# A change to a kernel

A Trainium2 kernel in raw Bass. Each change is traced through the code before it is run; then its result is given, and at the end why.

## The inputs

From the reference program:

~~~python
kernel_name = 'mk_hybrid_d1_jaxref_r8_364c13'
~~~

The reference program's inputs, by name, type and shape:

~~~text
L0_attn_a_x: float32 [4, 512, 512]
L0_attn_a_w1: float32 [512, 512]
L0_attn_a_w2: float32 [512, 512]
L0_attn_a_b2: float32 [512]
L0_attn_a_sparse_mask: float32 [512, 512]
L0_attn_b_Wqkv: float32 [512, 384]
L0_attn_b_bqkv: float32 [384]
L0_attn_b_Wo: float32 [128, 512]
L0_attn_b_bo: float32 [512]
L0_ffn_weight: float32 [512, 512]
L0_ffn_bias: float32 [512]
L0_ffn_centroids: float32 [64, 512]
L0_ffn_assignments: int32 [512]
~~~

## The kernel

This version passes the check below. Parts that the changes do not touch are left out, as marked.

~~~python
from contextlib import ExitStack
import concourse.bass as bass
from concourse import mybir
F32 = mybir.dt.float32
F32R = mybir.dt.float32r
I32 = mybir.dt.int32
ALU = mybir.AluOpType
ACT = mybir.ActivationFunctionType
AX = mybir.AxisListType
P = 128
NB, S, D = 4, 512, 512
TPB = S // P
NT = NB * TPB
KC = D // P
DH = D // 4
NC = 64
EPS = 1e-5
THRESHOLD = 0.01
INV_TEMPERATURE = 10.0
SCALE = float(DH) ** -0.5
T_BANKS = 4
M_BANKS = 4
FREED_BY_VECTOR = ("attn", "q", "k", "pv", "wo")
def schedule():
    o = []
    def step(*s):
        o.append(s)
    def transposed(what, b, t):
        step("T", what, b, t)
        step("lo", what, b, t)
    def residual(what, stage, b, t):
        step(what, "", b, t)
        step("stats", stage, b, t)
    for c in range(KC):
        step("T", "w2", 0, c)
        step("w1", "", 0, c)
        step("lo", "w2", 0, c)
    step("biases", "", 0, 0)
    for t in range(2):
        step("stats", 1, 0, t)
    for t in range(TPB):
        step("M", "attn", 0, t)
        step("mask_attn", "", 0, t)
        if t:
            step("split_attn", "", 0, t - 1)
            step("norm", 1, 0, t - 1)
        if t + 2 < TPB:
            step("stats", 1, 0, t + 2)
    step("T", "x1", 0, 0)
    step("split_attn", "", 0, TPB - 1)
    step("norm", 1, 0, TPB - 1)
    step("lo", "x1", 0, 0)
    for t in range(1, TPB):
        transposed("x1", 0, t)
    step("onehot", "", 0, 0)
    for t in range(TPB):
        step("T", "ffn", 0, t)
        if t:
            step("norm", 1, 1, t - 1)
        if t >= 2:
            step("T", "x1", 1, t - 2)
        step("M", "y1", 0, t)
        if t:
            residual("x1", 2, 0, t - 1)
        step("lo", "ffn", 0, t)
        if t >= 2:
            step("lo", "x1", 1, t - 2)
        step("stats", 1, 1, t)
        if t >= 2:
            step("norm", 2, 0, t - 2)
    transposed("cen", 0, 0)
    for b in range(1, NB):
        for t in range(TPB):
            jobs = []
            if b == 1 and t < 2:
                jobs.append(("x1", 1, t + 2))
            if b == 1 or t + 1 < TPB:
                jobs.append(("x2", b - 1, t + (b > 1)))
            for job in jobs:
                step("T", *job)
            step("M", "y1", b, t)
            if t:
                residual("x1", 2, b, t - 1)
            elif b == 1:
                residual("x1", 2, 0, TPB - 1)
            for job in jobs:
                step("lo", *job)
            if b == 1 and t == 0:
                step("norm", 1, 1, TPB - 1)
                step("norm", 2, 0, TPB - 2)
# ... lines 91 to 101 left out
        if b + 1 < NB:
            step("norm", 1, b + 1, TPB - 1)
            for t in range(TPB):
# ... lines 105 to 108 left out
                if t == 0:
                    step("norm", 2, b, TPB - 1)
                step("lo", "x1", b + 1, t)
                if t == TPB - 1:
                    step("lo", "x2", b, 0)
                if t == 0:
                    step("T", "tc2", b - 1, 0)
# ... lines 116 to 118 left out
    b = NB - 1
    step("T", "x2", b, 0)
    step("T", "x2", b, 1)
    step("norm", 2, b, TPB - 1)
    step("lo", "x2", b, 0)
    step("M", "dn2", b - 1, 0)
    step("lo", "x2", b, 1)
    step("T", "tc2", b - 1, 0)
    step("T", "x2", b, 2)
    step("T", "x2", b, 3)
    step("logit2", "", b - 1, 0)
    step("lo", "x2", b, 2)
    step("lo", "x2", b, 3)
    step("M", "dn2", b - 1, 1)
    for t in range(TPB):
        step("blend", 2, 0, t)
    step("prob2", "", b - 1, 0)
    last_batch_clusters(step, 2)
    residual("x2", 3, 0, 0)
    residual("x2", 3, 0, 1)
    step("norm", 3, 0, 0)
    residual("x2", 3, 0, 2)
    step("norm", 3, 0, 1)
    step("M", "dn2", b, TPB - 1)
    step("T", "x3", 0, 0)
    residual("x2", 3, 0, 3)
    step("norm", 3, 0, 2)
    step("T", "x3", 0, 1)
    step("lo", "x3", 0, 0)
    step("norm", 3, 0, 3)
    step("T", "x3", 0, 2)
    step("lo", "x3", 0, 1)
    blends = [("blend", 4, *divmod(n, TPB)) for n in range(NT - TPB)]
    step("early", "q", 0, 0)
    step("T", "x3", 0, 3)
    step("early", "k", 0, 0)
    step("early", "v", 0, 0)
    step("lo", "x3", 0, 2)
    step("lo", "x3", 0, 3)
    step("rows", "", 0, 0)
    for b in range(NB):
        step("M", "q", b, 0)
        if b:
            residual("x3", 4, b - 1, TPB - 1)
            step("norm", 4, b - 1, TPB - 2)
            transposed("x4", b - 1, 0)
        step("M", "k", b, 0)
        step("lo_q", "", b, 0)
        if b:
            step("norm", 4, b - 1, TPB - 1)
            transposed("x4", b - 1, 1)
        step("M", "v", b, 0)
        step("lo_k", "", b, 0)
        if b + 1 < NB:
            for t in range(TPB):
                step("bias_o", "", b, t)
                step("masked", "x2", b + 1, t)
        else:
            for t in range(TPB):
                step("bias_o", "", b, t)
        if b:
# ... lines 180 to 188 left out
        if b == NB - 1:
            for blend in blends[:TPB]:
                step(*blend)
        fill = [("dn4", b - 1, t) for t in range(TPB - 1)] if b else [("dn2", NB - 2, 2), ("dn2", NB - 2, 3)]
        if b == NB - 1:
            fill = fill[:2]
# ... lines 195 to 231 left out
        if b + 1 < NB:
            step("T", "x3", b + 1, 1)
            step("T", "x3", b + 1, 2)
            step("norm", 3, b + 1, TPB - 1)
            if b:
                step("M", "dn4", b - 1, TPB - 1)
        step("lo_o", "", b, 0)
        if b + 1 < NB:
            step("lo", "x3", b + 1, 1)
            step("lo", "x3", b + 1, 2)
            step("T", "x3", b + 1, TPB - 1)
        if b and b < NB - 1:
            step("prob4", "", b - 1, 0)
        for t in range(TPB):
            step("M", "wo", b, t)
        if b + 1 < NB:
            step("lo", "x3", b + 1, TPB - 1)
        for t in range(TPB - 1):
            residual("x3", 4, b, t)
            if t:
                step("norm", 4, b, t - 1)
    b = NB - 1
    step("M", "dn4", b - 1, 2)
    step("T", "x4", b, 0)
    residual("x3", 4, b, TPB - 1)
    step("norm", 4, b, TPB - 2)
    step("T", "x4", b, 1)
    step("lo", "x4", b, 0)
    step("norm", 4, b, TPB - 1)
    step("lo", "x4", b, 1)
    step("M", "dn4", b - 1, 3)
    step("T", "x4", b, 2)
    step("T", "x4", b, 3)
    for blend in blends[TPB:TPB + 2]:
        step(*blend)
    step("lo", "x4", b, 2)
    step("lo", "x4", b, 3)
    for blend in blends[TPB + 2:]:
        step(*blend)
    last_batch_clusters(step, 4)
    step("M", "dn4", b, TPB - 1)
    step("blend", 4, b, 0)
    for n in range(NT):
        if n in (NT - 6, NT - 4, NT - 2):
            step("blend", 4, b, (n - NT + 8) // 2)
        step("out", "", *divmod(n, TPB))
    return o
def last_batch_clusters(step, stage):
    b, dense = NB - 1, f"dn{stage}"
    if stage == 4:
        step("early", "cl4", b, 0)
    step("M", f"cl{stage}", b, 0)
    step("T", f"tc{stage}", b, 0)
    step(f"logit{stage}", "", b, 0)
    step("M", dense, b, 0)
    step("M", dense, b, 1)
    step(f"prob{stage}", "", b, 0)
    step(f"best{stage}", "", 0, 0)
    step(f"mask{stage}", "", 0, 0)
    step("M", dense, b, 2)
def program(nc, x_d, w1_d, w2_d, b2_d, sparse_d, wqkv_d, bqkv_d, wo_d, bo_d, ffn_d, fb_d, cen_d,
            assign_d, out_d):
    STEPS = schedule()
    T_AT = {}
    M_AT = {}
    for s in STEPS:
        if s[0] == "T":
            T_AT[s[1:]] = len(T_AT)
        if s[0] in ("best2", "best4"):
            T_AT[s[0], 0, 0] = len(T_AT)
        if s[0] in ("mask2", "mask4"):
            M_AT[s[0], 0, 0] = len(M_AT)
        if s[0] == "M":
            M_AT[s[1:]] = len(M_AT)
    M_JOBS = list(M_AT)
    STAT_AT = {s[1:]: n for n, s in enumerate([s for s in STEPS if s[0] == "stats"])}
    MASK_AT = {s[1:]: n for n, s in enumerate([s for s in STEPS if s[0] == "masked"])}
    BLEND_AT = {s[1:]: n for n, s in enumerate([s for s in STEPS if s[0] == "blend"])}
    BIAS_AT = {s[2:]: n for n, s in enumerate([s for s in STEPS if s[0] == "bias_o"])}
    NORM_AT = {s[1:]: n for n, s in enumerate([s for s in STEPS if s[0] == "norm"])}
    HI_JOBS = [j for j in T_AT if j[0] not in ("tc2", "tc4", "best2", "best4")]
    HI_AT = {j: n for n, j in enumerate(HI_JOBS)}
    SOFT = [(s[0][-1], s[2]) for s in STEPS if s[0] in ("logit2", "logit4")]
    assert list(T_AT.values()) == [T_AT[j] for j in [
        (s[1:] if s[0] == "lo" else ("tc" + s[0][-1], s[2], 0) if s[0] in ("logit2", "logit4") else (s[0], 0, 0))
        for s in STEPS if s[0] in ("lo", "logit2", "logit4", "best2", "best4")]]
    ctx = ExitStack()
    with ctx:
        def sb(name, shape, dt=F32):
            return ctx.enter_context(nc.sbuf_tensor(name, shape, dt))
        def sem(name):
            return ctx.enter_context(nc.semaphore(name))
        x_tok = sb("x_tok", [P, NT, D])
        y_tok = sb("y_tok", [P, NT, D])
        odd_hi = sb("odd_hi", [P, KC, S], F32R)
        odd_lo = sb("odd_lo", [P, KC, S], F32R)
# ... lines 328 to 331 left out
        w2_raw = sb("w2_raw", [P, KC, D])
        w1_raw = y_tok[:, KC:2 * KC, :]
        ffn_raw = w2_raw
        w1_hi, w1_lo = even_hi, even_lo
        w2t_hi = sb("w2t_hi", [P, KC, D], F32R)
        w2t_lo = sb("w2t_lo", [P, KC, D], F32R)
        pt_hi, pt_lo = w2t_hi, w2t_lo
        sparse = y_tok[:, NT - 2 * KC:NT - KC, :]
        attn_f = y_tok[:, NT - KC:NT, :]
        attn_hi = sb("attn_hi", [P, KC, D], F32R)
        attn_lo = sb("attn_lo", [P, KC, D], F32R)
# ... lines 343 to 372 left out
        csel1 = sb("csel1", [NC, 1])
        rows = sb("rows", [P, D])
        ident = sb("ident", [P, P])
        ones = sb("ones", [P, P], F32R)
        bias1 = sb("bias1", [P, D], F32R)
        bias2 = sb("bias2", [P, D], F32R)
        bias_raw = y_tok[0:33, 0:2, :]
        bqkv = sb("bqkv", [P, 3])
        bo = sb("bo", [P, D])
        half = sb("half", [P, 1])
        st = sb("st", [P, 2, 6])
        mv = sb("mv", [P, 4 * NT, 2])
        ve = sb("ve", [P, 4 * NT])
        rstd = sb("rstd", [P, 4 * NT])
        nbias = sb("nbias", [P, 4 * NT])
        mx = sb("mx", [P, NT])
        nmx = sb("nmx", [P, NT])
        den = sb("den", [P, NT])
        rden = sb("rden", [P, NT])
        cmx = sb("cmx", [P, TPB])
        csum = sb("csum", [P, TPB])
        crec = sb("crec", [P, TPB])
        qsel = sb("qsel", [P, 2, NT])
        t_bank = [ctx.enter_context(nc.psum_tensor(f"t_bank{i}", [P, 512], F32)) for i in range(T_BANKS)]
        m_bank = [ctx.enter_context(nc.psum_tensor(f"m_bank{i}", [P, 512], F32)) for i in range(M_BANKS)]
        ld = {k: sem("ld_" + k) for k in ("w2", "w1", "sparse", "x0", "x1", "x2", "x3", "ffn", "cen",
                                          "wqkv", "wo", "small", "rows", "bias")}
        consts = sem("consts")
        t_done = sem("t_done")
        t_hi = sem("t_hi")
        t_free = sem("t_free")
        m_done = sem("m_done")
        m_act = sem("m_act")
        m_dve = sem("m_dve")
        m_hi = sem("m_hi")
        stats_done = sem("stats_done")
        rstd_done = sem("rstd_done")
        norm_done = sem("norm_done")
        w1_hi_done = sem("w1_hi_done")
        w1_split = sem("w1_split")
        attn_hi_done = sem("attn_hi_done")
        attn_split = sem("attn_split")
        bias_hi = sem("bias_hi")
        bias_split = sem("bias_split")
        late_split = sem("late_split")
        x1_done = sem("x1_done")
        x2_done = sem("x2_done")
        out_done = sem("out_done")
        bo_added = sem("bo_added")
# ... lines 422 to 434 left out
        def m_freed(m):
            if M_JOBS[m][0] == "mask2":
                return rows_done, 1
            dve = M_JOBS[m][0] in FREED_BY_VECTOR
            n = sum((j[0] in FREED_BY_VECTOR) == dve and j[0] not in ("mask2", "mask4") for j in M_JOBS[:m + 1])
            return (m_dve if dve else m_act), n
        def feat(tensor, t):
            return tensor[:, :, t * P:(t + 1) * P]
        def clustered_in(b):
            return (odd_hi, odd_lo) if b == NB - 1 else (even_hi, even_lo)
        def f32(ap):
            return ap.bitcast(F32)
        def split_of(what, b, t):
            if what in ("x1", "x3"):
                return feat(odd_hi, t), feat(odd_lo, t)
            if what in ("x2", "x4"):
                hi, lo = clustered_in(b)
                return feat(hi, t), feat(lo, t)
            if what == "w2":
                return w2t_hi[:, t, :], w2t_lo[:, t, :]
            if what == "ffn":
                return ffn_hi[:, t, :], ffn_lo[:, t, :]
            if what == "cen":
                return cen_hl[:, :, 0:NC], cen_hl[:, :, NC:2 * NC]
            if what == "v":
                return v_hi, v_lo
            return feat(pt_hi, t), feat(pt_lo, t)
        def bank_view(what, bank):
            if what == "cen":
                return bank[:, 0:KC * NC].rearrange("p (k c) -> p k c", k=KC)
            if what in ("w2", "ffn", "v"):
                return bank[:, :]
            return bank[:, :].rearrange("p (k c) -> p k c", k=KC)
        block = ctx.enter_context(nc.Block())
        @block.sync
        def _(sp):
            rows_of = lambda d: d.rearrange("(c p) n -> p c n", p=P)
            def load_x(b):
                sp.dma_start(x_tok[:, b * TPB:(b + 1) * TPB, :], rows_of(x_d[b])).then_inc(ld[f"x{b}"], 16)
            sp.dma_start(w2_raw[:, :, :], rows_of(w2_d)).then_inc(ld["w2"], 16)
            sp.dma_start(w1_raw[:, :, :], rows_of(w1_d)).then_inc(ld["w1"], 16)
            load_x(0)
            sp.dma_start(sparse, rows_of(sparse_d)).then_inc(ld["sparse"], 16)
            sp.dma_start(cen_raw, cen_d).then_inc(ld["cen"], 16)
            sp.wait_ge(t_done, T_AT["w2", 0, KC - 1] + 1)
            sp.dma_start(ffn_raw[:, :, :], rows_of(ffn_d)).then_inc(ld["ffn"], 16)
            load_x(1)
            sp.wait_ge(attn_split, KC)
            sp.dma_start(wo_raw, wo_d).then_inc(ld["wo"], 16)
            sp.dma_start(wqkv_raw, rows_of(wqkv_d)).then_inc(ld["wqkv"], 16)
            load_x(2)
            load_x(3)
            outs = [b * TPB + t for kind, _, b, t in STEPS if kind == "out"]
            for at, n in enumerate(outs):
                sp.wait_ge(out_done, at + 1)
                sp.dma_start(out_d[n // TPB, (n % TPB) * P:(n % TPB + 1) * P, :], x_tok[:, n, :]).then_inc(stored, 16)
            sp.wait_ge(stored, 16 * NT)
        @block.gpsimd
        def _(pool):
            pchained = [0]
            def link(ins):
                pchained[0] += 1
                ins.then_inc(pchain, 1)
                pool.wait_ge(pchain, pchained[0])
            pool.memset(ident[:, :], 0.0).then_inc(pchain, 1)
# ... lines 500 to 504 left out
            pool.memset(f32(ones[:, :]), 1.0).then_inc(consts, 1)
            pool.memset(f32(bias1[:, :]), 0.0).then_inc(consts, 1)
            pool.memset(f32(bias2[:, :]), 0.0).then_inc(consts, 1)
            pool.memset(f32(csel[:, :]), 0.0).then_inc(consts, 1)
# ... lines 509 to 512 left out
            def split_late(part, c):
                if (part, c) == ("hi", 0):
                    pool.wait_ge(ld["wqkv"], 16)
                    pool.wait_ge(ld["wo"], 16)
                if (part, c) == ("lo", 0):
                    pool.wait_ge(late_split, KC + 1)
# ... lines 519 to 525 left out
            for kind, what, b, t in STEPS:
                n = b * TPB + t
                if kind == "stats":
# ... lines 529 to 533 left out
                    pool.tensor_scalar(nbias[:, i:i + 1], mv[:, i, 0:1], rstd[:, i:i + 1], -1.0, ALU.mult,
                                       ALU.mult).then_inc(rstd_done, 1)
                    if (what == 2 and b >= 1 or what == 1 and b >= 2) and pieces:
                        split_late(*pieces.pop(0))
                elif kind == "masked" and (what, b, t) in MASK_AT:
                    pool.wait_ge(rows_done, 1)
                    pool.wait_ge(*m_freed(M_AT["dn2", b, t]))
                    pool.tensor_tensor(y_tok[:, n, :], y_tok[:, n, :], rows[:, :], ALU.mult).then_inc(y_masked, 1)
                elif kind == "bias_o":
                    pool.wait_ge(norm_done, NORM_AT[3, b, t] + 1)
                    if n == 0:
                        pool.wait_ge(ld["bias"], 16)
                    pool.tensor_tensor(x_tok[:, n, :], x_tok[:, n, :], bo[:, :], ALU.add).then_inc(bo_added, 1)
        @block.scalar
        def _(act):
            act.dma_start(bias_raw[0:1, 0, :], b2_d.rearrange("(a n) -> a n", a=1)).then_inc(ld["rows"], 16)
            act.dma_start(bias_raw[32:33, 0, :], b2_d.rearrange("(a n) -> a n", a=1)).then_inc(ld["rows"], 16)
            act.dma_start(bias_raw[0:1, 1, :], fb_d.rearrange("(a n) -> a n", a=1)).then_inc(ld["rows"], 16)
            act.dma_start(bias_raw[32:33, 1, :], fb_d.rearrange("(a n) -> a n", a=1)).then_inc(ld["rows"], 16)
            act.dma_start(bqkv[:, :], bqkv_d.rearrange("(j p) -> p j", p=P),
                          allow_slow_non_contiguous=True).then_inc(ld["small"], 16)
            act.dma_start(assign, assign_d.rearrange("(a n) -> a n", a=1).broadcast_to([P, D])).then_inc(ld["small"], 16)
            act.dma_start(bo[:, :], bo_d.rearrange("(a n) -> a n", a=1).broadcast_to([P, D])).then_inc(ld["bias"], 16)
            for kind, what, b, t in STEPS:
                n = b * TPB + t
                if kind == "biases":
                    act.wait_ge(ld["rows"], 64)
                    act.wait_ge(consts, 8)
                    for j, bias in enumerate((bias1, bias2)):
                        act.activation(bias[32:33, :], bias_raw[32:33, j, :], ACT.Copy).then_inc(bias_hi, 1)
                        act.activation(bias[0:1, :], bias_raw[0:1, j, :], ACT.Copy).then_inc(bias_hi, 1)
                elif kind == "w1":
                    if t == 0:
                        act.wait_ge(ld["w1"], 16)
                    act.activation(w1_hi[:, t, :], w1_raw[:, t, :], ACT.Copy).then_inc(w1_hi_done, 1)
                elif kind == "norm":
                    i = (what - 1) * NT + n
                    dst = (xn_odd, xn_even)[(what - 1) % 2]
                    act.wait_ge(rstd_done, STAT_AT[what, b, t] + 1)
                    if b:
                        act.wait_ge(t_done, T_AT[f"x{what}", b - 1, t] + 1)
                    elif what >= 3:
                        act.wait_ge(t_done, T_AT[f"x{what - 2}", NB - 1, t] + 1)
                    act.activation(dst[:, t, :], x_tok[:, n, :], ACT.Identity, bias=nbias[:, i:i + 1],
                                   scale=rstd[:, i:i + 1]).then_inc(norm_done, 1)
                elif kind == "T" and (what, b, t) in HI_AT:
                    j = T_AT[what, b, t]
                    act.wait_ge(t_done, j + 1)
                    if what == "x1" and b >= 1:
                        act.wait_ge(m_done, M_AT["y1", b - 1, t] + 1)
                    elif what == "x2" and b == NB - 1:
                        act.wait_ge(m_done, M_AT["y1", b, t] + 1)
                    elif what == "x2":
                        act.wait_ge(m_done, (M_AT["dn2", b - 1, t] if b else M_AT["attn", 0, KC - 1]) + 1)
                    elif what == "x3":
                        act.wait_ge(m_done, (M_AT["v", b - 1, 0] if b else M_AT["dn2", NB - 1, t]) + 1)
                    elif what == "x4" and b == NB - 1:
                        act.wait_ge(m_done, M_AT["v", b, 0] + 1)
                    elif what == "x4":
                        act.wait_ge(m_done, (M_AT["dn4", b - 1, t] if b else M_AT["dn2", NB - 2, t]) + 1)
                    elif what in ("p", "v") and b >= 1:
                        act.wait_ge(m_done, M_AT["pv", b - 1, 0] + 1)
                    elif what in ("p", "v"):
                        act.wait_ge(m_done, M_AT["y1", NB - 1, TPB - 1] + 1)
                    act.activation(split_of(what, b, t)[0], bank_view(what, t_bank[j % T_BANKS]), ACT.Copy).then_inc(t_hi, 1)
                elif kind == "split_attn":
                    act.wait_ge(*m_freed(M_AT["attn", 0, t]))
                    act.activation(attn_hi[:, t, :], attn_f[:, t, :], ACT.Copy).then_inc(attn_hi_done, 1)
                elif kind == "M" and what != "attn" and what != "wo":
                    m = M_AT[what, b, t]
                    bank = m_bank[m % M_BANKS]
                    if what != "sc":
                        act.wait_ge(m_done, m + 1)
                    if what == "y1":
                        if n >= 2:
                            act.wait_ge(x1_done, n - 1)
                        act.activation(gelu[:, n % 2, :], bank[:, :], ACT.Gelu).then_inc(m_act, 1)
                    elif what in ("dn2", "dn4"):
# ... lines 612 to 615 left out
                        elif n == NT - 2:
                            act.wait_ge(x1_done, NT)
                        act.activation(y_tok[:, n, :], bank[:, :], ACT.Copy).then_inc(m_act, 1)
                    elif what in ("cl2", "cl4"):
                        if what == "cl2" and b:
                            act.wait_ge(t_done, T_AT["tc2", b - 1, 0] + 1)
                        if what == "cl4":
                            act.wait_ge(t_done, (T_AT["tc4", b - 1, 0] if b else T_AT["tc2", NB - 1, 0]) + 1)
                        act.activation(lg[:, :], bank[:, :], ACT.Copy).then_inc(m_act, 1)
                    elif what in ("q", "k"):
                        if b:
                            act.wait_ge(m_done, M_AT["sc", b - 1, TPB - 1] + 1)
                        j = "qk".index(what)
                        if b == 0 and what == "q":
                            act.wait_ge(ld["small"], 32)
                        act.activation((q_hi, k_hi)[j], bank[:, :], ACT.Identity,
                                       bias=bqkv[:, j:j + 1]).then_inc(m_hi, 1)
# ... lines 633 to 638 left out
                    elif what == "pv":
                        if b:
                            act.wait_ge(m_done, M_AT["wo", b - 1, TPB - 1] + 1)
                        act.activation(o_hi, bank[:, :], ACT.Copy).then_inc(m_hi, 1)
                elif kind == "exp":
# ... lines 644 to 652 left out
                elif kind == "rows":
                    m = M_AT["mask2", 0, 0]
                    act.wait_ge(x2_done, TPB)
                    act.activation(rows[:, :], m_bank[m % M_BANKS][:, :], ACT.Copy).then_inc(rows_done, 1)
        @block.vector
        def _(dve):
            chained = [0]
            def link(ins):
                chained[0] += 1
                ins.then_inc(chain, 1)
                dve.wait_ge(chain, chained[0])
            for kind, what, b, t in STEPS:
# ... lines 665 to 675 left out
                elif kind == "stats":
                    i = (what - 1) * NT + n
                    at = STAT_AT[what, b, t]
                    if what == 1:
                        dve.wait_ge(ld[f"x{b}"], 16)
                    elif what == 4:
                        dve.wait_ge(*m_freed(M_AT["wo", b, t]))
# ... lines 683 to 686 left out
                elif kind == "w1":
                    dve.wait_ge(w1_hi_done, t + 1)
                    dve.tensor_tensor(w1_lo[:, t, :], w1_raw[:, t, :], f32(w1_hi[:, t, :]),
                                      ALU.subtract).then_inc(w1_split, 1)
                elif kind == "mask_attn":
                    m = M_AT["attn", 0, t]
                    if t == 0:
                        dve.wait_ge(ld["sparse"], 16)
                    dve.wait_ge(m_done, m + 1)
                    dve.tensor_tensor(attn_f[:, t, :], m_bank[m % M_BANKS][:, :], sparse[:, t, :],
                                      ALU.mult).then_inc(m_dve, 1)
                elif kind == "split_attn":
                    dve.wait_ge(attn_hi_done, t + 1)
                    dve.tensor_tensor(attn_lo[:, t, :], attn_f[:, t, :], f32(attn_hi[:, t, :]),
                                      ALU.subtract).then_inc(attn_split, 1)
                elif kind == "onehot":
                    dve.wait_ge(consts, 8)
                    dve.wait_ge(ld["small"], 32)
                    dve.tensor_scalar(onehot[:, :], assign, cluster[:, 0:1], None, ALU.is_equal)\
                       .then_inc(onehot_done, 1)
                elif kind == "x1":
                    dve.wait_ge(*m_freed(M_AT["y1", b, t]))
                    dve.tensor_tensor(x_tok[:, n, :], x_tok[:, n, :], gelu[:, n % 2, :], ALU.add).then_inc(x1_done, 1)
                elif kind == "blend":
# ... lines 711 to 715 left out
                elif kind == "out" or kind == "x2" and b == 0:
                    m = M_AT["mask2" if kind == "x2" else "mask4", 0, 0]
                    dve.wait_ge(m_done, m + 1)
                    dve.wait_ge(blended, BLEND_AT[2 if kind == "x2" else 4, b, t] + 1)
                    ins = dve.copy_predicated(x_tok[:, n, :], m_bank[m % M_BANKS][:, :].bitcast(I32), y_tok[:, n, :])
                    ins.then_inc(out_done if kind == "out" else x2_done, 1)
                elif kind == "x2":
                    dve.wait_ge(y_masked, MASK_AT[kind, b, t] + 1)
# ... lines 724 to 732 left out
                elif kind == "lo_o":
# ... lines 734 to 736 left out
                    dve.wait_ge(m_hi, 3 * b + 3)
                    dve.tensor_tensor(o_lo, m_bank[m % M_BANKS][:, :], f32(o_hi), ALU.subtract).then_inc(m_dve, 1)
                elif kind == "exp":
                    m = M_AT["sc", b, t]
                    dve.wait_ge(m_done, m + 1)
                    link(dve.tensor_reduce(out=mx[:, n:n + 1], in_=m_bank[m % M_BANKS][:, :], op=ALU.max, axis=AX.X))
                    dve.tensor_scalar(nmx[:, n:n + 1], mx[:, n:n + 1], -SCALE, None, ALU.mult).then_inc(max_done, 1)
                elif kind == "x3":
                    m = M_AT["wo", b, t]
                    dve.wait_ge(m_done, m + 1)
                    dve.wait_ge(bo_added, BIAS_AT[b, t] + 1)
                    dve.scalar_tensor_tensor(out=x_tok[:, n, :], in0=m_bank[m % M_BANKS][:, :],
# ... lines 749 to 787 left out
        def _(pe):
            pe.wait_ge(consts, 8)
            def products(bank, pairs, bias=None, first=True, last=True):
                count = 3 * len(pairs) + (bias is not None)
                n = 0
                for (a_hi, a_lo), (w_hi, w_lo) in pairs:
                    for a, w in ((a_hi, w_hi), (a_lo, w_hi), (a_hi, w_lo)):
                        ins = pe.matmul(bank, a, w, start=(first and n == 0), stop=(last and n == count - 1))
                        n += 1
                if bias is not None:
                    pe.wait_ge(bias_split, 2)
                    ins = pe.matmul(bank, ones[:, :], bias[:, :], start=False, stop=True)
                return ins
            def t_free_for(j):
                if j >= T_BANKS:
                    pe.wait_ge(t_free, j - T_BANKS + 1)
                return t_bank[j % T_BANKS]
            def m_free_for(m):
                if m >= M_BANKS:
                    pe.wait_ge(*m_freed(m - M_BANKS))
                return m_bank[m % M_BANKS][:, :]
            def split_ready(what, b, t):
                pe.wait_ge(t_free, T_AT[what, b, t] + 1)
            def columns_of(kind, what, b):
                if kind == "early":
                    return slice(0, S // 2)
                return slice(S // 2 if ("early", what, b, 0) in STEPS else 0, S)
            for kind, what, b, t in STEPS:
                n = b * TPB + t
                if kind == "T":
                    j = T_AT[what, b, t]
                    bank = t_free_for(j)
                    if what in ("x1", "x2", "x3", "x4"):
                        stage = int(what[1])
                        src = (xn_odd, xn_even)[(stage - 1) % 2][:, t, :]
                        pe.wait_ge(norm_done, NORM_AT[stage, b, t] + 1)
                        blocks = [src[:, c * P:(c + 1) * P] for c in range(KC)]
                    elif what in ("w2", "ffn"):
                        raw = w2_raw if what == "w2" else ffn_raw
                        if t == 0:
                            pe.wait_ge(ld[what], 16)
                        blocks = [raw[:, c, t * P:(t + 1) * P] for c in range(KC)]
                    elif what == "cen":
                        pe.wait_ge(ld["cen"], 16)
                        blocks = [cen_raw[:, c * P:(c + 1) * P] for c in range(KC)]
                    elif what == "v":
                        pe.wait_ge(*m_freed(M_AT["v", b, 0]))
                        blocks = [vt[:, c * P:(c + 1) * P] for c in range(KC)]
                    elif what == "p":
                        pe.wait_ge(*m_freed(M_AT["sc", b, t]))
                        blocks = [p_tok[:, t, c * P:(c + 1) * P] for c in range(KC)]
                    else:
                        pe.wait_ge(*m_freed(M_AT["cl" + what[-1], b, 0]))
                        blocks = [lg[:, c * P:(c + 1) * P] for c in range(TPB)]
                    for c, blk in enumerate(blocks):
                        r = blk.shape[0]
                        ins = pe.transpose(bank[:, c * r:(c + 1) * r], blk, ident[0:r, 0:r])
                    ins.then_inc(t_done, 1)
                elif kind in ("M", "early"):
                    m = M_AT[what, b, t]
                    bank = m_free_for(m)
                    tokens = columns_of(kind, what, b)
                    tiles = tokens.stop // P
                    cols = slice(t * P, (t + 1) * P)
                    if what == "attn":
                        for c in range(KC):
                            if t == 0:
                                pe.wait_ge(w1_split, c + 1)
                                split_ready("w2", 0, c)
                            ins = products(bank, [((w1_hi[:, c, cols], w1_lo[:, c, cols]),
                                                   (w2t_hi[:, c, :], w2t_lo[:, c, :]))], first=c == 0, last=c == KC - 1)
                    elif what == "y1":
                        if b == 0 and t == 0:
                            pe.wait_ge(attn_split, KC)
                        split_ready("x1", b, t)
                        ins = products(bank, [((odd_hi[:, c, cols], odd_lo[:, c, cols]),
                                               (attn_hi[:, c, :], attn_lo[:, c, :])) for c in range(KC)], bias1)
                    elif what in ("cl2", "cl4"):
                        if what == "cl2" and b == 0:
                            split_ready("cen", 0, 0)
                        split_ready("x" + what[-1], b, tiles - 1)
                        for c in range(KC):
                            for h, a in enumerate(clustered_in(b)):
                                ins = pe.matmul(bank[:, tokens], cen_hl[:, c, :], a[:, c, tokens],
                                                start=(c + h == 0), stop=(c == KC - 1 and h == 1))
                    elif what in ("dn2", "dn4"):
                        if what == "dn2" and n == 0:
                            split_ready("ffn", 0, KC - 1)
                        hi, lo = clustered_in(b)
                        ins = products(bank, [((hi[:, c, cols], lo[:, c, cols]),
                                               (ffn_hi[:, c, :], ffn_lo[:, c, :])) for c in range(KC)], bias2)
                    elif what in ("q", "k", "v"):
                        w = slice("qkv".index(what) * DH, ("qkv".index(what) + 1) * DH)
                        if kind == "early" and what == "q":
                            pe.wait_ge(late_split, 2 * KC + 2)
                        if what == "q":
                            split_ready("x3", b, tiles - 1)
                        ins = products(bank[:, tokens], [((wqkv_hi[:, c, w], wqkv_lo[:, c, w]),
                                                          (odd_hi[:, c, tokens], odd_lo[:, c, tokens]))
                                                         for c in range(KC)])
                    elif what == "sc":
                        if t == 0:
                            pe.wait_ge(*m_freed(M_AT["k", b, 0]))
                        ins = products(bank, [((q_hi[:, cols], q_lo[:, cols]), (k_hi, k_lo))])
                    elif what == "pv":
                        split_ready("v", b, 0)
                        split_ready("p", b, TPB - 1)
                        ins = products(bank, [((v_hi[:, c * P:(c + 1) * P], v_lo[:, c * P:(c + 1) * P]),
                                               (pt_hi[:, c, :], pt_lo[:, c, :])) for c in range(KC)])
                    elif what == "wo":
                        if t == 0:
                            pe.wait_ge(*m_freed(M_AT["pv", b, 0]))
                        ins = products(bank, [((o_hi[:, cols], o_lo[:, cols]), (wo_hi[:, :], wo_lo[:, :]))])
                    if kind == "M":
                        ins.then_inc(m_done, 1)
                elif kind in ("best2", "best4"):
                    j = T_AT[kind, 0, 0]
                    bank = t_free_for(j)
                    pe.wait_ge(best_done, 1 + (kind == "best4"))
                    pe.transpose(bank[0:NC, 0:P], best1[:, :], ident[:, :]).then_inc(t_done, 1)
                elif kind in ("mask2", "mask4"):
                    m = M_AT[kind, 0, 0]
                    bank = m_free_for(m)
                    pe.wait_ge(csel_done, 1 + (kind == "mask4"))
                    pe.wait_ge(onehot_done, 1)
                    pe.matmul(bank[:, :], csel[:, :], onehot[:, :], start=True, stop=True).then_inc(m_done, 1)
_INS = ["L0_attn_a_x", "L0_attn_a_w1", "L0_attn_a_w2", "L0_attn_a_b2", "L0_attn_a_sparse_mask", "L0_attn_b_Wqkv",
        "L0_attn_b_bqkv", "L0_attn_b_Wo", "L0_attn_b_bo", "L0_ffn_weight", "L0_ffn_bias", "L0_ffn_centroids",
        "L0_ffn_assignments"]
def kernel(**inputs):
# ... lines 918 to 922 left out
    for name in _INS:
        a = np.ascontiguousarray(inputs[name])
        arrays[f"in_{name}"] = a
        args.append(nc.dram_tensor(f"in_{name}", a.shape, mybir.dt.from_np(a.dtype), kind="ExternalInput").ap())
    out = nc.dram_tensor("out", (NB, S, D), F32, kind="ExternalOutput").ap()
# ... lines 928 to 931 left out
~~~

## The check

Each version is built for the chip and then run in the instruction-level simulator with its race detector on. The run must end, and the outputs must be finite and agree with the reference within bounds. A version can fail by a data race, a semaphore race, a deadlock, NaN or inf, wrong values, a read of memory that it has not written, or a refusal by the build. The simulator fills memory that was never written with NaN and refuses most reads of bytes that still belong to an earlier tile.

## Change 1, to the kernel above

~~~diff
--- before.py
+++ after.py
@@ -35,23 +35,21 @@
         step("T", "w2", 0, c)
         step("w1", "", 0, c)
         step("lo", "w2", 0, c)
-    step("biases", "", 0, 0)
-    for t in range(2):
-        step("stats", 1, 0, t)
     for t in range(TPB):
         step("M", "attn", 0, t)
-        step("mask_attn", "", 0, t)
-        if t:
-            step("split_attn", "", 0, t - 1)
-            step("norm", 1, 0, t - 1)
-        if t + 2 < TPB:
-            step("stats", 1, 0, t + 2)
-    step("T", "x1", 0, 0)
-    step("split_attn", "", 0, TPB - 1)
-    step("norm", 1, 0, TPB - 1)
+        step("stats", 1, 0, t)
+        step("norm", 1, 0, t)
+    for t in range(TPB):
+        step("T", "x1", 0, t)
+    step("biases", "", 0, 0)
+    step("mask_attn", "", 0, 0)
     step("lo", "x1", 0, 0)
     for t in range(1, TPB):
-        transposed("x1", 0, t)
+        step("mask_attn", "", 0, t)
+        step("split_attn", "", 0, t - 1)
+    step("split_attn", "", 0, TPB - 1)
+    for t in range(1, TPB):
+        step("lo", "x1", 0, t)
     step("onehot", "", 0, 0)
     for t in range(TPB):
         step("T", "ffn", 0, t)
@@ -150,8 +148,8 @@
     step("lo", "x3", 0, 1)
     blends = [("blend", 4, *divmod(n, TPB)) for n in range(NT - TPB)]
     step("early", "q", 0, 0)
+    step("early", "k", 0, 0)
     step("T", "x3", 0, 3)
-    step("early", "k", 0, 0)
     step("early", "v", 0, 0)
     step("lo", "x3", 0, 2)
     step("lo", "x3", 0, 3)
@@ -262,11 +260,11 @@
     step("M", "dn4", b - 1, 3)
     step("T", "x4", b, 2)
     step("T", "x4", b, 3)
-    for blend in blends[TPB:TPB + 2]:
+    for blend in blends[TPB:TPB + 3]:
         step(*blend)
     step("lo", "x4", b, 2)
     step("lo", "x4", b, 3)
-    for blend in blends[TPB + 2:]:
+    for blend in blends[TPB + 3:TPB + 6]:
         step(*blend)
     last_batch_clusters(step, 4)
     step("M", "dn4", b, TPB - 1)
@@ -274,6 +272,8 @@
     for n in range(NT):
         if n in (NT - 6, NT - 4, NT - 2):
             step("blend", 4, b, (n - NT + 8) // 2)
+        if n == NT - 8:
+            step("blend", 4, b - 1, TPB - 1)
         step("out", "", *divmod(n, TPB))
     return o
 def last_batch_clusters(step, stage):
@@ -283,6 +283,8 @@
     step("M", f"cl{stage}", b, 0)
     step("T", f"tc{stage}", b, 0)
     step(f"logit{stage}", "", b, 0)
+    if stage == 4:
+        step("blend", 4, b - 1, TPB - 2)
     step("M", dense, b, 0)
     step("M", dense, b, 1)
     step(f"prob{stage}", "", b, 0)
@@ -395,8 +397,10 @@
         qsel = sb("qsel", [P, 2, NT])
         t_bank = [ctx.enter_context(nc.psum_tensor(f"t_bank{i}", [P, 512], F32)) for i in range(T_BANKS)]
         m_bank = [ctx.enter_context(nc.psum_tensor(f"m_bank{i}", [P, 512], F32)) for i in range(M_BANKS)]
-        ld = {k: sem("ld_" + k) for k in ("w2", "w1", "sparse", "x0", "x1", "x2", "x3", "ffn", "cen",
+        ld = {k: sem("ld_" + k) for k in ("sparse", "x0", "x1", "x2", "x3", "ffn", "cen",
                                           "wqkv", "wo", "small", "rows", "bias")}
+        ld_w2 = [sem(f"ld_w2_{c}") for c in range(KC)]
+        ld_w1 = [sem(f"ld_w1_{c}") for c in range(KC)]
         consts = sem("consts")
         t_done = sem("t_done")
         t_hi = sem("t_hi")
@@ -471,8 +475,10 @@
             rows_of = lambda d: d.rearrange("(c p) n -> p c n", p=P)
             def load_x(b):
                 sp.dma_start(x_tok[:, b * TPB:(b + 1) * TPB, :], rows_of(x_d[b])).then_inc(ld[f"x{b}"], 16)
-            sp.dma_start(w2_raw[:, :, :], rows_of(w2_d)).then_inc(ld["w2"], 16)
-            sp.dma_start(w1_raw[:, :, :], rows_of(w1_d)).then_inc(ld["w1"], 16)
+            for c in range(KC):
+                cols = slice(c * P, (c + 1) * P)
+                sp.dma_start(w2_raw[:, :, cols], rows_of(w2_d[:, cols])).then_inc(ld_w2[c], 16)
+                sp.dma_start(w1_raw[:, c, :], w1_d[cols, :]).then_inc(ld_w1[c], 16)
             load_x(0)
             sp.dma_start(sparse, rows_of(sparse_d)).then_inc(ld["sparse"], 16)
             sp.dma_start(cen_raw, cen_d).then_inc(ld["cen"], 16)
@@ -563,8 +569,7 @@
                         act.activation(bias[32:33, :], bias_raw[32:33, j, :], ACT.Copy).then_inc(bias_hi, 1)
                         act.activation(bias[0:1, :], bias_raw[0:1, j, :], ACT.Copy).then_inc(bias_hi, 1)
                 elif kind == "w1":
-                    if t == 0:
-                        act.wait_ge(ld["w1"], 16)
+                    act.wait_ge(ld_w1[t], 16)
                     act.activation(w1_hi[:, t, :], w1_raw[:, t, :], ACT.Copy).then_inc(w1_hi_done, 1)
                 elif kind == "norm":
                     i = (what - 1) * NT + n
@@ -824,8 +829,10 @@
                         blocks = [src[:, c * P:(c + 1) * P] for c in range(KC)]
                     elif what in ("w2", "ffn"):
                         raw = w2_raw if what == "w2" else ffn_raw
-                        if t == 0:
-                            pe.wait_ge(ld[what], 16)
+                        if what == "w2":
+                            pe.wait_ge(ld_w2[t], 16)
+                        elif t == 0:
+                            pe.wait_ge(ld["ffn"], 16)
                         blocks = [raw[:, c, t * P:(t + 1) * P] for c in range(KC)]
                     elif what == "cen":
                         pe.wait_ge(ld["cen"], 16)
@@ -843,25 +850,31 @@
                         r = blk.shape[0]
                         ins = pe.transpose(bank[:, c * r:(c + 1) * r], blk, ident[0:r, 0:r])
                     ins.then_inc(t_done, 1)
+                elif kind == "M" and what == "attn":
+                    for c in range(KC) if t == 0 else ():
+                        pe.wait_ge(w1_split, c + 1)
+                        split_ready("w2", 0, c)
+                        for i in range(TPB):
+                            rows_i = slice(i * P, (i + 1) * P)
+                            ins = products(m_bank[i][:, :], [((w1_hi[:, c, rows_i], w1_lo[:, c, rows_i]),
+                                                              (w2t_hi[:, c, :], w2t_lo[:, c, :]))],
+                                           first=c == 0, last=c == KC - 1)
+                            if c == KC - 1:
+                                ins.then_inc(m_done, 1)
                 elif kind in ("M", "early"):
                     m = M_AT[what, b, t]
                     bank = m_free_for(m)
                     tokens = columns_of(kind, what, b)
                     tiles = tokens.stop // P
                     cols = slice(t * P, (t + 1) * P)
-                    if what == "attn":
+                    if what == "y1":
+                        split_ready("x1", b, t)
                         for c in range(KC):
-                            if t == 0:
-                                pe.wait_ge(w1_split, c + 1)
-                                split_ready("w2", 0, c)
-                            ins = products(bank, [((w1_hi[:, c, cols], w1_lo[:, c, cols]),
-                                                   (w2t_hi[:, c, :], w2t_lo[:, c, :]))], first=c == 0, last=c == KC - 1)
-                    elif what == "y1":
-                        if b == 0 and t == 0:
-                            pe.wait_ge(attn_split, KC)
-                        split_ready("x1", b, t)
-                        ins = products(bank, [((odd_hi[:, c, cols], odd_lo[:, c, cols]),
-                                               (attn_hi[:, c, :], attn_lo[:, c, :])) for c in range(KC)], bias1)
+                            if n == 0:
+                                pe.wait_ge(attn_split, c + 1)
+                            ins = products(bank, [((odd_hi[:, c, cols], odd_lo[:, c, cols]),
+                                                   (attn_hi[:, c, :], attn_lo[:, c, :]))],
+                                           bias1 if c == KC - 1 else None, first=c == 0, last=c == KC - 1)
                     elif what in ("cl2", "cl4"):
                         if what == "cl2" and b == 0:
                             split_ready("cen", 0, 0)
~~~

### Trace

**Step 1. Hunks in order.**
- H1, schedule head: `stats`/`norm` now follow each `M attn`, the four `T x1` come next, then `biases`, `mask_attn`, `split_attn` and `lo x1`. Touches t_bank, m_bank, `st`, xn_odd, odd_hi/lo, t_free, m_dve, attn_split.
- H2: `early k` moves before `T x3 0 3`. Touches one m_bank, t_done and the waits of `m_free_for`.
- H3, H4, H5: the stage 4 blends are redistributed around `lo x4`, `logit4` and `out`.
- H6: `ld["w2"]`, `ld["w1"]` become four semaphores each.
- H7: the w2 and w1 loads are cut into four DMAs each.
- H8: act `w1` waits on `ld_w1[t]`.
- H9: PE `T w2` waits on `ld_w2[t]`.
- H10: attn runs as one c-outer loop over four banks; y1 waits on attn_split chunk by chunk.

**Step 2. H1, order of transposes.** T order is w2 0..3 (j 0..3), x1 0..3 (j 4..7), ffn 0 (j 8). The lo order is w2 0..3, x1 0, x1 1..3, then ffn 0, so the assert on T_AT holds. `T x1 0 0` waits t_free >= 1 and `T x1 0 3` waits t_free >= 4; both come from `lo w2`. `T ffn 0` waits t_free >= 5, from `lo x1 0`. No cycle there.

**Step 3. H1, can `biases` block?** Act reaches it after the four x1 hi copies, which wait t_done 5..8. PE supplies those after attn, needing norm_done 1..4. The norms stand earlier on act and need rstd_done 1..4; the DVE stats stand before `biases` on DVE. The chain runs forward only. bias_raw is y_tok[0:33, 0:2], disjoint from w1_raw (4..7), sparse (8..11) and attn_f (12..15). The DVE biases lines are left out. `pe.wait_ge(bias_split, 2)` still guards the first use.

**Step 4. H1, mask and split.** `mask_attn t` waits m_done >= t+1. Act `split_attn t` waits m_dve >= t+1. DVE order is mask 0, lo x1 0, mask 1, split 0, mask 2, split 1, mask 3, split 2, split 3. Split 0 on DVE needs attn_hi_done 1, which needs only mask 0. The sync wait `attn_split, KC` still comes after all masks and after `biases`, so the wo/wqkv loads keep those orderings, whatever their left-out views alias.

**Step 5. H10, attn.** `for c in range(KC) if t == 0 else ():` gives four trips at t=0 and none later. Each trip writes m_bank[0..3]; at c=3 m_done goes 1, 2, 3, 4, matching M_AT 0..3. Each bank is its own accumulation group: start at c=0, stop at c=3. Bank 0 is read after m_done 1, when its last matmul is complete and PE writes only other banks. Waits are w1_split >= c+1 and t_free >= c+1, both supplied by engines not waiting on PE beyond `T w2`. No bank needs freeing, since these are the first uses.

**Step 6. H10, y1.** For c=0..2 each `products` call has three matmuls, with start only at c=0 and no stop. At c=3 count is 4, so n=2 does not stop and the bias matmul does. That is the same thirteen matmuls in the same order. The lo chunk c is covered by `attn_split >= c+1`, and DVE increments in order t=0..3.

**Step 7. H6 to H9, loads.** `T w2 t` reads `raw[:, c, t*P:(t+1)*P]` for all c, exactly what DMA t writes through `w2_raw[:, :, cols]`. Act `w1 t` reads `w1_raw[:, t, :]`, written by `w1_d[cols, :]`. Each semaphore has one DMA and reaches 16, so the hazard of two in-flight DMAs sharing a semaphore, named in the Trainium skill's DMA page, does not arise. The ffn reload waits t_done >= 4, past all four w2 reads. Six more semaphores is small against the 256 on the core, of which some are reserved. No printed use of the old keys remains.

**Step 8. H2, which bank does `early k` want?** Question: what does `m_free_for` wait on? The M_AT tail comes from printed steps. `last_batch_clusters(step, 2)` adds cl2, dn2 (3,0), dn2 (3,1), mask2, dn2 (3,2). Then comes `M dn2 3 3`. After it no M step stands until `M q 0`, `M k 0`, `M v 0`, because `early` adds nothing. With mask2 = m: dn2 (3,2) = m+1, dn2 (3,3) = m+2, q = m+3, k = m+4, v = m+5. M_BANKS is 4, so `early k` takes mask2's bank and runs `pe.wait_ge(*m_freed(m))`. That function returns `rows_done, 1` for mask2. `early q` waits on dn2 (3,1), which act frees without trouble.

**Step 9. H2, who raises rows_done?** The `rows` step on act: `act.activation(rows[:, :], ...).then_inc(rows_done, 1)`. In the schedule it stands after `T x3 0 3`, `early v` and both `lo x3`. Act handles `T x3 0 3` before it, because ("x3", 0, 3) is in HI_AT: `act.wait_ge(t_done, j + 1)`. t_done reaches j+1 only when PE performs `T x3 0 3`.

PE order before the change: early q, T x3 0 3, early k. After it: early q, early k, T x3 0 3. PE therefore stands at `rows_done >= 1`; act stands at `t_done >= j+1`; PE would give that increment only after the wait. Act cannot skip forward, since its program is one stream in STEPS order. The cycle closes on two engines and does not depend on timing.

**Step 10. Escapes from the cycle.** Could rows_done come from elsewhere? The only printed increment is in `rows`; Pool's `masked` only waits on it. Could t_done already be high? It is incremented once per T or best job, in order, and T x3 0 3 is job j, so at most j is reached. Before the move, PE issued that transpose first, act copied it, then `rows` released the bank.

**Step 11. H3 to H5, briefly.** There are twelve blends (4, 0..2, t). `blends[:4]` stay, `[4:7]` and `[7:10]` follow, (2,2) lands after `logit4`, and (2,3) at n = 8, before `out` 8. `out` 11 needs (2,3), present. BLEND_AT follows STEPS, and (3,0) comes before n = 8, so order is consistent. The DVE blend body is left out.

**Step 12. Weighing.** The head of the kernel, the attn loop and the split loads come out consistent. The moved `early k` makes PE wait for rows_done while the transpose that act needs before `rows` is still behind it. That is certain on every schedule, and no earlier fault was found. The forecast is a deadlock between PE and act near the start of the third stage.

Verdict before the run: it deadlocks (chance of passing: 3 in 100).

### Result

The version deadlocked.

~~~text
DeadlockException: Deadlock detected!
simulate(): machine quiescent with 41 timeline(s) still parked — deadlock:
  core 0 I-1719: parked on SemWait { wait: SyncWait { sync_type: semaphore, id: 122, ant_name: Some("t_hi"), wait_mode: sem_ge_imm, wait_value: Some(45), wait_reg: None }, receive_overhead_ns: 7 }
  core 0 I-3144: parked on SemWait { wait: SyncWait { sync_type: semaphore, id: 147, ant_name: Some("rows_done"), wait_mode: sem_ge_imm, wait_value: Some(1), wait_reg: None }, receive_overhead_ns: 29 }
[cut]
~~~

## Trying a fix

Steps 8 to 10 found this fault. The parked `rows_done` wait for 1 is PE's at `early k` or Pool's in `masked`; the cut message names no engine. Job ("x3", 0, 3) is the 45th of HI_JOBS, so `t_hi` 45 is ScalarE's missing copy, likely awaited by VectorE's `lo`.

~~~diff
--- before.py
+++ after.py
@@ -149,4 +149,5 @@
     blends = [("blend", 4, *divmod(n, TPB)) for n in range(NT - TPB)]
     step("early", "q", 0, 0)
+    step("rows", "", 0, 0)
     step("early", "k", 0, 0)
     step("T", "x3", 0, 3)
@@ -154,5 +155,4 @@
     step("lo", "x3", 0, 2)
     step("lo", "x3", 0, 3)
-    step("rows", "", 0, 0)
     for b in range(NB):
         step("M", "q", b, 0)
~~~

ScalarE now reads mask2's bank before it waits for `T x3 0 3`, so `early k` can stay ahead of that transpose. `rows` needs `x2_done` 4, which VectorE raises before the statistics that `norm 3 0 3`, already earlier on ScalarE, awaits; no new cycle follows. No buffer or count changes. The remaining risk is a second fault in the reordered head or the blends, whose bodies are partly left out. Chance of passing: 87 in 100.

The patched version passed the check.

The run confirms that the cycle is gone and that no second fault stood behind it in the simulator; the patched version was not run on a chip. The patch cures the fault: PE still waits for `rows_done` before it reuses the bank. It gives up no part of the change, but ScalarE now takes `rows` ahead of its `T x3 0 3` copy. That VectorE's `lo` awaits `t_hi` was a guess at left-out lines. No hunk is proven alone.

## Why change 1 failed

The rule comes from the code: each engine follows its one stream in STEPS order, so a wait must not stand ahead of the step on the same engine that its supplier needs first. Before the change, PE issued `T x3 0 3` ahead of `early k`; act could make its copy and go on to `rows`, which releases the bank. A chip would hang too (not run).

The trace in hindsight. The forecast was right. Steps 8 and 9 decided it, and they hold. Recounted: thirteen matmuls per y1, six net new semaphores, twelve early blends. Step 3 leaned on the left-out biases code on DVE, and step 11 on the left-out blend body. The patched version passes with the reordered head, the split loads, the moved `early k` and the moved blends unchanged, so those doubts are settled for the simulator.

To carry over. When a step that claims a rotating PSUM bank moves earlier on PE, find which job held that bank and which engine frees it, then check that the freeing step does not stand behind something PE now issues later.
